# A change to a kernel

A Trainium2 kernel in raw Bass. Each change is traced through the code before it is run; then its result is given, and at the end why.

## The inputs

From the reference program:

~~~python
kernel_name = 'mk_metaformer_d2_conv_nhwc512_r4_a82363'
~~~

The reference program's inputs, by name, type and shape:

~~~text
x: float32 [16, 16, 16, 128]
L0_conv_Wq: float32 [128, 64]
L0_conv_bq: float32 [64]
L0_conv_Wk: float32 [128, 64]
L0_conv_bk: float32 [64]
L0_conv_Wv: float32 [128, 64]
L0_conv_bv: float32 [64]
L0_conv_Wr: float32 [64, 128]
L0_conv_br: float32 [128]
L0_ffn_Wg: float32 [128, 8]
L0_ffn_W1: float32 [8, 128, 512]
L0_ffn_b1: float32 [8, 512]
L0_ffn_W2: float32 [8, 512, 128]
L0_ffn_b2: float32 [8, 128]
L1_conv_kernel: float32 [3, 3, 16, 128]
L1_conv_bias: float32 [128]
L1_ffn_W1: float32 [512, 128]
L1_ffn_b1: float32 [512]
L1_ffn_W2: float32 [512, 512]
L1_ffn_b2: float32 [512]
L1_ffn_W3: float32 [128, 512]
L1_ffn_b3: float32 [128]
~~~

## The kernel

This version passes the check below. Parts that the changes do not touch are left out, as marked.

~~~python
from contextlib import ExitStack
import concourse.bass as bass
from concourse import mybir
F32 = mybir.dt.float32
F16 = mybir.dt.float16
BF16 = mybir.dt.bfloat16
ACT = mybir.ActivationFunctionType
ALU = mybir.AluOpType
AX = mybir.AxisListType
B, HW, C = 16, 16, 128
NPOS = HW * HW
TOK = B * NPOS
TILE = 512
IPT = TILE // NPOS
NT = TOK // TILE
PAIRS = NT // 2
QT = TILE // 128
DIM = 64
NE, HID = 8, 512
MC = HID // 128
TAPS = 9
PAD = HW + 2
STEPS = NPOS - 1
DT = 1.0 / STEPS
WSCALE = 256.0
NB = 2 * MC + 1
LN_CONV, LN_TOK = 1e-6, 1e-5
def build(nc, x, wkq, wv, wr, bkq, bv, br, wg, w1, b1, w2, b2, ck, cb, r1, r2, r3, rb, ident, iota, sel_e, sel_r, out):
    ctx = ExitStack()
    with ctx:
        def sb(name, shape, dt=F32):
            return ctx.enter_context(nc.sbuf_tensor(name, shape, dt))
        def sem(name):
            return ctx.enter_context(nc.semaphore(name))
        X = sb("X", [128, TOK])
        N = sb("N", [128, TOK])
        XT = sb("XT", [128, 2, QT, 128])
        ONES = sb("ONES", [128, 128])
        ID = sb("ID", [128, 128])
        D = sb("D", [128, 2, TILE])
        SQ = sb("SQ", [128, 2, TILE])
        SD = sb("SD", [128, 2, TILE])
        WKQ = sb("WKQ", [128, 128])
        WV = sb("WV", [128, DIM])
        WR = sb("WR", [DIM, 128])
        BKQ = sb("BKQ", [128, 1])
        BV = sb("BV", [DIM, 1])
        BR = sb("BR", [128, 1])
        KQ = sb("KQ", [128, 2, TILE])
        V = sb("V", [DIM, 2, TILE])
        TK = sb("TK", [128, 2, QT, 128])
        NM = sb("NM", [DIM, 2, 2 * IPT])
        SE = sb("SE", [DIM, 2, 2 * IPT])
        RP = sb("RP", [DIM, 2, IPT])
        GD = sb("GD", [DIM, 2, IPT, 128])
        OT = sb("OT", [DIM, 2, TILE])
        WG = sb("WG", [128, 128])
        LG = sb("LG", [128, 2, TILE])
        GP = sb("GP", [128, NT * QT, NE])
        GA = sb("GA", [128, NT * QT, NE])
        GO = sb("GO", [128, NT * QT, NE])
        GQ = sb("GQ", [128, NT * QT, NE])
        GR = sb("GR", [128, 8, NT * QT])
        IOTA = sb("IOTA", [128, NE])
        SS = sb("SS", [128, 2, QT, NE])
        ST = sb("ST", [NE, TOK])
        EPS = sb("EPS", [128, 2])
        SELE = sb("SELE", [NE, NE, 128])
        W1 = sb("W1", [128, NE, HID])
        B1 = sb("B1", [128, NE, MC])
        W2 = sb("W2", [128, NE, MC, 128])
        B2 = sb("B2", [NE, 128])
        G = sb("G", [128, 2, MC, TILE])
        CK = sb("CK", [128, TAPS, 128])
        CB = sb("CB", [128, 1])
        NP = sb("NP", [128, B, PAD, PAD])
        RH1, RL1 = sb("RH1", [128, MC, 128], F16), sb("RL1", [128, MC, 128], F16)
        RH2, RL2 = sb("RH2", [128, MC, MC, 128], F16), sb("RL2", [128, MC, MC, 128], F16)
        RH3, RL3 = sb("RH3", [128, MC, 128], F16), sb("RL3", [128, MC, 128], F16)
        RB = sb("RB", [NB, 5, 128])
        RBP = sb("RBP", [NB, 2, 128], BF16)
        BI = sb("BI", [128, 128], BF16)
        SELR = sb("SELR", [128, 3 * MC * B + B])
        SR = sb("SR", [128, 3 * MC * B + B], BF16)
        Z = sb("Z", [128, 2, B], F16)
        ZF = sb("ZF", [128, B])
        Y = sb("Y", [128, B])
        YA = sb("YA", [128, B])
        HA, HB = sb("HA", [128, MC, 2, B], F16), sb("HB", [128, MC, 2, B], F16)
        HAF, HBF = sb("HAF", [128, MC, B]), sb("HBF", [128, MC, B])
        HR = sb("HR", [128, MC, B])
        RW = G[:, :, :, :].rearrange("p a m n -> p (a m n)")
        R1F, R2F, R3F = RW[:, 0:512], RW[:, 512:2560], RW[:, 2560:3072]
        YS = N[:, :].rearrange("p (b s) -> p b s", b=B)
        PS = [ctx.enter_context(nc.psum_tensor(f"PS{i}", [128, 512], F32)) for i in range(8)]
        PA, PB = PS[0:2], PS[2:4]
# ... lines 97 to 103 left out
        ln_sd, ln_rec, ln_out = sem("ln_sd"), sem("ln_rec"), sem("ln_out")
# ... lines 105 to 110 left out
        np_zero, cv_y, cv_x = sem("np_zero"), sem("cv_y"), sem("cv_x")
        rk_split = sem("rk_split")
        rk_w, rk_z1, rk_zf, rk_z2, rk_y, rk_ya, rk_ys = (sem("rk_" + k) for k in ("w", "z1", "zf", "z2", "y", "ya", "ys"))
        rk_u, rk_a1, rk_af, rk_a2 = (sem("rk_" + k) for k in ("u", "a1", "af", "a2"))
        rk_v, rk_r, rk_b1, rk_bf, rk_b2, rk_k = (sem("rk_" + k) for k in ("v", "r", "b1", "bf", "b2", "k"))
        o_s, o_tr, o_c = sem("o_s"), sem("o_tr"), sem("o_c")
        o_out = [sem("o_out0"), sem("o_out1")]
        block = ctx.enter_context(nc.Block())
        def tile(i, par):
            return bass.ts(2 * i + par, TILE)
        def xblocks(dram, i, par):
            return dram[bass.ts(2 * i + par, TILE), :].rearrange("(q p) c -> p q c", p=128)
        WEIGHTS = [(ID[:, :], ident), (WKQ[:, :], wkq), (WV[:, :], wv), (WR[:, :], wr), (BKQ[:, :], bkq),
                   (BV[:, :], bv), (BR[:, :], br), (WG[:, 0:NE], wg), (B1[:, :, :], b1), (B2[:, :], b2),
                   (CB[:, :], cb), (IOTA[:, :], iota), (SELE[:, :, :], sel_e), (SELR[:, :], sel_r),
                   (RB[:, 0, :], rb), (W1[:, :, :], w1), (W2[:, :, :, :], w2), (R1F, r1), (R2F, r2), (R3F, r3)]
# ... lines 127 to 147 left out
        def _(gp):
            nc.gpsimd.memset(WG[:, :], 0.0).then_inc(ck_zero, 1)
            nc.gpsimd.memset(CK[:, :, :], 0.0).then_inc(ck_zero, 1)
            nc.gpsimd.memset(NP[:, :, :, :], 0.0).then_inc(np_zero, 1)
            gp.wait_ge(rk_y, 1)
            nc.gpsimd.tensor_copy(YS[:, :, 0], Y[:, :]).then_inc(rk_ys, 1)
            with gp.Fori(0, STEPS) as s:
                gp.wait_ge(rk_y, s + 2)
                nc.gpsimd.tensor_copy(YS[:, :, bass.ds(s + 1, 1)], Y[:, :].unsqueeze(2)).then_inc(rk_ys, 1)
        @block.tensor
        def _(pe):
            mm = nc.tensor.matmul
            def layer_norm(p):
                with pe.Fori(0, PAIRS) as i:
                    for par in range(2):
                        if p == 0:
                            pe.wait_ge(x_c, 2 * i + par + 1)
                        mm(PA[par][:, :], ONES[:, :], X[:, tile(i, par)], start=True, stop=True).then_inc(ln_mean, 1)
                    for par in range(2):
                        pe.wait_ge(ln_sq, NT * p + 2 * i + par + 1)
                        mm(PB[par][:, :], ONES[:, :], SQ[:, par], start=True, stop=True).then_inc(ln_var, 1)
# ... lines 169 to 176 left out
            pe.wait_ge(x_c, NT)
            layer_norm(0)
            with pe.Fori(0, PAIRS) as i:
                for par in range(2):
                    pe.wait_ge(ln_out, 2 * i + par + 1)
                    if par == 0:
                        pe.wait_ge(ln_sd, NT)
# ... lines 184 to 208 left out
            with pe.Fori(0, PAIRS) as i:
                for par in range(2):
                    pe.wait_ge(ln_out, NT + 2 * i + par + 1)
                    if par == 0:
                        pe.wait_ge(ln_sd, 2 * NT)
                    mm(PA[par][:, :], WG[:, :], N[:, tile(i, par)], start=True, stop=True).then_inc(g_l, 1)
                for par in range(2):
                    pe.wait_ge(g_lc, 2 * i + par + 1)
# ... lines 217 to 227 left out
            PH, PSC, PACC = PS[0:4], PS[4:6], PS[6]
# ... lines 229 to 231 left out
                def down(e):
                    for m in range(MC):
                        pe.wait_ge(mo_d, t * (NE * MC) + e * MC + m + 1)
                        mm(PACC[:, :], W2[:, e, m], G[:, e % 2, m], start=False,
                           stop=(e == NE - 1 and m == MC - 1)).then_inc(mo_w, 1)
# ... lines 237 to 259 left out
            FIRST = X[:, :].rearrange("p (b s) -> p b s", b=B)[:, :, 0]
# ... lines 261 to 263 left out
            PU, PV, PK = PS[4:6], PS[6:8], PS[0]
            S1, S2, S3 = SR[:, 0:64], SR[:, 64:192], SR[:, 192:208]
            def bias_u():
                for h in range(2):
                    mm(PU[h][:, 0:2 * B], BI[:, :], S1[:, bass.ts(h, 2 * B)], start=True, stop=False)
            pe.wait_ge(rk_w, 1)
            pe.wait_ge(cv_x, NT)
            bias_u()
            with pe.Fori(0, STEPS) as s:
                for j in range(4):
                    def half(h):
                        return 8 * s + 2 * j + h + 1
                    pe.wait_ge(rk_z1, 4 * s + j + 1)
                    for m in range(MC):
                        o = PU[m // 2][:, bass.ts(m % 2, B)]
                        mm(o, RH1[:, m], Z[:, 0], start=False, stop=False)
                        mm(o, RL1[:, m], Z[:, 0], start=False, stop=False)
                    pe.wait_ge(rk_z2, 4 * s + j + 1)
                    for m in range(MC):
                        t = mm(PU[m // 2][:, bass.ts(m % 2, B)], RH1[:, m], Z[:, 1], start=False, stop=(m % 2 == 1))
                        if m % 2:
                            t.then_inc(rk_u, 1)
                    for h in range(2):
                        mm(PV[h][:, 0:4 * B], BI[:, :], S2[:, bass.ts(h, 4 * B)], start=True, stop=False)
                    for kh in range(2):
                        pe.wait_ge(rk_a1, half(kh))
                        for m in range(MC):
                            for k in (2 * kh, 2 * kh + 1):
                                mm(PV[m // 2][:, 2 * B * (m % 2):2 * B * (m % 2) + B], RL2[:, k, m], HA[:, k, 0],
                                   start=False, stop=False)
                    pe.wait_ge(rk_a2, half(1))
                    for k in range(2):
                        for m in range(MC):
                            mm(PV[m // 2][:, bass.ts(m % 2, 2 * B)], RH2[:, k, m], HA[:, k], start=False, stop=False)
                    for m in range(MC):
                        for k in (2, 3):
                            t = mm(PV[m // 2][:, bass.ts(m % 2, 2 * B)], RH2[:, k, m], HA[:, k], start=False,
                                   stop=(m % 2 == 1 and k == 3))
                        if m % 2:
                            t.then_inc(rk_v, 1)
                    mm(PK[:, 0:B], BI[:, :], S3, start=True, stop=False)
                    bias_u()
                    for kh in range(2):
                        pe.wait_ge(rk_b1, half(kh))
                        for k in (2 * kh, 2 * kh + 1):
                            mm(PK[:, 0:B], RH3[:, k], HB[:, k, 0], start=False, stop=False)
                            mm(PK[:, 0:B], RL3[:, k], HB[:, k, 0], start=False, stop=False)
                    pe.wait_ge(rk_b2, half(1))
                    for k in range(MC):
                        t = mm(PK[:, 0:B], RH3[:, k], HB[:, k, 1], start=False, stop=(k == MC - 1))
                    t.then_inc(rk_k, 1)
            for h in range(2):
                mm(PU[h][:, 0:2 * B], BI[:, :], S1[:, bass.ts(h, 2 * B)], start=False, stop=True)
            with pe.Fori(0, PAIRS) as i:
                for par in range(2):
                    pe.wait_ge(o_s, 2 * i + par + 1)
                    for q in range(QT):
                        t = nc.tensor.transpose(PS[2 + par][:, bass.ts(q, 128)], SQ[:, par, bass.ts(q, 128)], ID[:, :])
# ... lines 322 to 324 left out
        def _(act):
            A = nc.scalar.activation
            def layer_norm(p, eps):
                with act.Fori(0, PAIRS) as i:
                    for par in range(2):
                        act.wait_ge(ln_dev, NT * p + 2 * i + par + 1)
                        A(SQ[:, par], D[:, par], ACT.Square).then_inc(ln_sq, 1)
                    for par in range(2):
                        act.wait_ge(ln_var, NT * p + 2 * i + par + 1)
                        A(SD[:, par], PB[par][:, :], ACT.Sqrt, bias=EPS[:, eps:eps + 1]).then_inc(ln_sd, 1)
# ... lines 335 to 340 left out
            with act.Fori(0, PAIRS) as i:
# ... lines 342 to 371 left out
            act.wait_ge(rk_w, 1)
# ... lines 373 to 385 left out
            PU = PS[4:6]
            with act.Fori(0, STEPS) as s:
                for j in range(4):
                    for h in range(2):
                        act.wait_ge(rk_u, 8 * s + 2 * j + h + 1)
                        src = PU[h][:, 0:2 * B].rearrange("p (m b) -> p m b", m=2)
                        A(HA[:, 2 * h:2 * h + 2, 0], src, ACT.Tanh, scale=1.0 / WSCALE).then_inc(rk_a1, 1)
                        A(HAF[:, 2 * h:2 * h + 2], src, ACT.Tanh, scale=1.0 / WSCALE).then_inc(rk_af, 1)
                    for h in range(2):
                        act.wait_ge(rk_r, 8 * s + 2 * j + h + 1)
                        src = HR[:, 2 * h:2 * h + 2]
                        A(HB[:, 2 * h:2 * h + 2, 0], src, ACT.Tanh, scale=1.0 / WSCALE).then_inc(rk_b1, 1)
                        A(HBF[:, 2 * h:2 * h + 2], src, ACT.Tanh, scale=1.0 / WSCALE).then_inc(rk_bf, 1)
            with act.Fori(0, PAIRS) as i:
                for par in range(2):
                    act.wait_ge(o_tr, 2 * i + par + 1)
                    if par == 0:
                        act.wait_ge(o_out[0], 16 * i)
                        act.wait_ge(o_out[1], 16 * i)
                    nc.scalar.copy(XT[:, par].rearrange("p q c -> p (q c)"), PS[2 + par][:, :]).then_inc(o_c, 1)
        @block.vector
        def _(dve):
            v = nc.vector
            TT, TS, STT = v.tensor_tensor, v.tensor_scalar, v.scalar_tensor_tensor
            def layer_norm(p):
                with dve.Fori(0, PAIRS) as i:
                    for par in range(2):
                        dve.wait_ge(ln_mean, NT * p + 2 * i + par + 1)
                        TT(D[:, par], X[:, tile(i, par)], PA[par][:, :], ALU.subtract).then_inc(ln_dev, 1)
                    for par in range(2):
                        dve.wait_ge(ln_sd, NT * p + 2 * i + par + 1)
                        v.reciprocal(SD[:, par], SD[:, par]).then_inc(ln_rec, 1)
                    for par in range(2):
                        dve.wait_ge(ln_rec, NT * p + 2 * i + par + 1)
                        if p == 2:
                            dst = NP[:, bass.ts(2 * i + par, IPT), 1:HW + 1, 1:HW + 1]
                            TT(dst, D[:, par].rearrange("p (b y x) -> p b y x", b=IPT, y=HW),
                               SD[:, par].rearrange("p (b y x) -> p b y x", b=IPT, y=HW), ALU.mult).then_inc(ln_out, 1)
                        else:
                            TT(N[:, tile(i, par)], D[:, par], SD[:, par], ALU.mult).then_inc(ln_out, 1)
                    dve.wait_ge(ln_out, NT * p + 2 * i + 2)
            v.memset(EPS[:, 0:1], LN_CONV)
            v.memset(EPS[:, 1:2], LN_TOK)
            v.memset(BI[:, :], 0.0)
# ... lines 430 to 433 left out
            PARTS = [(RH1, RL1, R1F, "p m n -> p (m n)"), (RH2, RL2, R2F, "p k m n -> p (k m n)"),
                     (RH3, RL3, R3F, "p m n -> p (m n)")]
            for hi, _lo, src, flat in PARTS:
                TS(hi[:].rearrange(flat), src, WSCALE, None, ALU.mult).then_inc(rk_split, 1)
            dve.wait_ge(rk_split, 3)
            for hi, lo, src, flat in PARTS:
                STT(lo[:].rearrange(flat), src, WSCALE, hi[:].rearrange(flat), ALU.mult, ALU.subtract).then_inc(rk_split, 1)
            v.tensor_copy(SR[:, :], SELR[:, :]).then_inc(rk_split, 1)
            TS(RB[:, 1], RB[:, 0], WSCALE, None, ALU.mult).then_inc(rk_split, 1)
            dve.wait_ge(rk_split, 8)
            v.tensor_copy(BI[0:NB, :], RB[:, 1]).then_inc(rk_split, 1)
            dve.wait_ge(rk_split, 9)
            TT(RB[:, 2], RB[:, 1], BI[0:NB, :], ALU.subtract).then_inc(rk_split, 1)
            dve.wait_ge(rk_split, 10)
            v.tensor_copy(RBP[:, 0], RB[:, 2]).then_inc(rk_split, 1)
            dve.wait_ge(rk_split, 11)
            v.tensor_copy(BI[32:32 + NB, :], RBP[:, 0])
            TT(RB[:, 3], RB[:, 2], RBP[:, 0], ALU.subtract).then_inc(rk_split, 1)
            dve.wait_ge(rk_split, 12)
            v.tensor_copy(BI[64:64 + NB, :], RB[:, 3]).then_inc(rk_w, 1)
# ... lines 454 to 484 left out
            def link(ins):
                links[0] += 1
                ins.then_inc(g_v, 1)
                dve.wait_ge(g_v, links[0])
            ALL = [128, NT * QT, NE]
            def wide(k):
                return GR[:, k].unsqueeze(2).to_broadcast(ALL)
            IO = IOTA[:, :].unsqueeze(1).to_broadcast(ALL)
# ... lines 493 to 535 left out
            FIRST = X[:, :].rearrange("p (b s) -> p b s", b=B)[:, :, 0]
# ... lines 537 to 541 left out
            TT(Z[:, 0], D[:, 0, 0:B], SD[:, 0, 0:B], ALU.mult).then_inc(rk_z1, 1)
            TT(Y[:, :], D[:, 0, 0:B], SD[:, 0, 0:B], ALU.mult).then_inc(rk_y, 1)
            dve.wait_ge(rk_y, 1)
            dve.wait_ge(rk_z1, 1)
            TT(Z[:, 1], Y[:, :], Z[:, 0], ALU.subtract).then_inc(rk_z2, 1)
            STAGE = [DT / 2, DT / 2, DT]
            WEIGHT = [DT / 6, DT / 3, DT / 3, DT / 6]
            PV, PK = PS[6:8], PS[0][:, 0:B]
            with dve.Fori(0, STEPS) as s:
                for j in range(4):
                    for h in range(2):
                        dve.wait_ge(rk_af, 8 * s + 2 * j + h + 1)
                        sl = slice(2 * h, 2 * h + 2)
                        TT(HA[:, sl, 1], HAF[:, sl], HA[:, sl, 0], ALU.subtract).then_inc(rk_a2, 1)
                    for h in range(2):
                        dve.wait_ge(rk_v, 8 * s + 2 * j + h + 1)
                        v.tensor_reduce(HR[:, 2 * h:2 * h + 2], PV[h][:, 0:4 * B].rearrange("p (m c b) -> p m b c", m=2, c=2),
                                        AX.X, ALU.add).then_inc(rk_r, 1)
                    for h in range(2):
                        dve.wait_ge(rk_bf, 8 * s + 2 * j + h + 1)
                        sl = slice(2 * h, 2 * h + 2)
                        TT(HB[:, sl, 1], HBF[:, sl], HB[:, sl, 0], ALU.subtract).then_inc(rk_b2, 1)
                    dve.wait_ge(rk_k, 4 * s + j + 1)
                    if j < 3:
                        STT(Z[:, 0], PK, STAGE[j] / WSCALE, Y[:, :], ALU.mult, ALU.add).then_inc(rk_z1, 1)
                        STT(ZF[:, :], PK, STAGE[j] / WSCALE, Y[:, :], ALU.mult, ALU.add).then_inc(rk_zf, 1)
                        dve.wait_ge(rk_zf, 3 * s + j + 1)
                        TT(Z[:, 1], ZF[:, :], Z[:, 0], ALU.subtract).then_inc(rk_z2, 1)
                        if j:
                            dve.wait_ge(rk_ya, 3 * s + j)
                        STT(YA[:, :], PK, WEIGHT[j] / WSCALE, (YA if j else Y)[:, :], ALU.mult, ALU.add).then_inc(rk_ya, 1)
                    else:
                        dve.wait_ge(rk_ya, 3 * s + 3)
                        STT(Z[:, 0], PK, WEIGHT[3] / WSCALE, YA[:, :], ALU.mult, ALU.add).then_inc(rk_z1, 1)
                        dve.wait_ge(rk_ys, s + 1)
                        STT(Y[:, :], PK, WEIGHT[3] / WSCALE, YA[:, :], ALU.mult, ALU.add).then_inc(rk_y, 1)
                        dve.wait_ge(rk_y, s + 2)
                        TT(Z[:, 1], Y[:, :], Z[:, 0], ALU.subtract).then_inc(rk_z2, 1)
# ... lines 580 to 584 left out
def kernel(**inputs):
# ... lines 586 to 590 left out
    sel_r = np.zeros((128, 3 * MC * B + B), np.float32)
    for part in range(3):
        for m in range(MC):
            sel_r[32 * part + m, m * B:(m + 1) * B] = 1
            sel_r[32 * part + MC + m, MC * B + 2 * m * B:MC * B + (2 * m + 1) * B] = 1
        sel_r[32 * part + 2 * MC, 3 * MC * B:] = 1
    sel_e = np.zeros((NE, NE, 128), np.float32)
    for e in range(NE):
        sel_e[e, e] = 1
    arrays = {
# ... lines 601 to 614 left out
        "rb": np.concatenate([f["L1_ffn_b1"].reshape(MC, 128), f["L1_ffn_b2"].reshape(MC, 128), f["L1_ffn_b3"][None]]),
        "ident": np.eye(128, dtype=np.float32),
        "iota": np.tile(np.arange(NE, dtype=np.float32), (128, 1)),
        "sel_e": sel_e, "sel_r": sel_r,
# ... lines 619 to 621 left out
    for name, a in arrays.items():
        feed[f"in_{name}"] = t(a)
        args.append(nc.dram_tensor(f"in_{name}", a.shape, mybir.dt.from_np(a.dtype), kind="ExternalInput").ap())
    args.append(nc.dram_tensor("out", (TOK, C), F32, kind="ExternalOutput").ap())
# ... lines 626 to 629 left out
~~~

## The check

Each version is built for the chip and then run in the instruction-level simulator with its race detector on. The run must end, and the outputs must be finite and agree with the reference within bounds. A version can fail by a data race, a semaphore race, a deadlock, NaN or inf, wrong values, a read of memory that it has not written, or a refusal by the build. The simulator fills memory that was never written with NaN and refuses most reads of bytes that still belong to an earlier tile. The race detector takes semaphore waits and drains, with what follows from them, as order. Queue order serves between TensorE's matmuls and transposes, except in the row-tile case below; on another engine it does not order a compute instruction's write after an earlier compute instruction's read, whatever the distance. It also counts as data races, when nothing orders them, two engines on one PSUM bank and 32-partition quadrant, reads included; two matmuls from different row tiles of one tiling mode into one bank and quadrant; and two Pool instructions in which different Q7 cores both read or both write the same 16 partitions, the cores being counted from each operand's start partition. A wait on an engine's compute instruction covers its earlier compute instructions. Most reads of SBUF or PSUM bytes last written under another tensor's name are refused, padding included.

## Change 1, to the kernel above

~~~diff
--- before.py
+++ after.py
@@ -22,10 +22,12 @@
 PAD = HW + 2
 STEPS = NPOS - 1
 DT = 1.0 / STEPS
-WSCALE = 256.0
-NB = 2 * MC + 1
+SCALE_V = 2.0 ** 8
+SCALE_U = 2.0 ** 16
+COEF = (DT / 2, DT, DT / 6)
+COEF_OF = (0, 0, 1, 2)
 LN_CONV, LN_TOK = 1e-6, 1e-5
-def build(nc, x, wkq, wv, wr, bkq, bv, br, wg, w1, b1, w2, b2, ck, cb, r1, r2, r3, rb, ident, iota, sel_e, sel_r, out):
+def build(nc, x, wkq, wv, wr, bkq, bv, br, wg, w1, b1, w2, b2, ck, cb, r1, r2, r3, r3n, rb1, rb2, rb3, ident, iota, sel_e, out):
     ctx = ExitStack()
     with ctx:
         def sb(name, shape, dt=F32):
@@ -46,16 +48,16 @@
         BKQ = sb("BKQ", [128, 1])
         BV = sb("BV", [DIM, 1])
         BR = sb("BR", [128, 1])
-        KQ = sb("KQ", [128, 2, TILE])
+        KQ = D
         V = sb("V", [DIM, 2, TILE])
-        TK = sb("TK", [128, 2, QT, 128])
+        TK = SQ[:, :, :].rearrange("p a (q c) -> p a q c", q=QT)
         NM = sb("NM", [DIM, 2, 2 * IPT])
         SE = sb("SE", [DIM, 2, 2 * IPT])
         RP = sb("RP", [DIM, 2, IPT])
         GD = sb("GD", [DIM, 2, IPT, 128])
-        OT = sb("OT", [DIM, 2, TILE])
+        OT = SD[0:DIM, :, :]
         WG = sb("WG", [128, 128])
-        LG = sb("LG", [128, 2, TILE])
+        LG = SQ
         GP = sb("GP", [128, NT * QT, NE])
         GA = sb("GA", [128, NT * QT, NE])
         GO = sb("GO", [128, NT * QT, NE])
@@ -74,25 +76,34 @@
         CK = sb("CK", [128, TAPS, 128])
         CB = sb("CB", [128, 1])
         NP = sb("NP", [128, B, PAD, PAD])
-        RH1, RL1 = sb("RH1", [128, MC, 128], F16), sb("RL1", [128, MC, 128], F16)
         RH2, RL2 = sb("RH2", [128, MC, MC, 128], F16), sb("RL2", [128, MC, MC, 128], F16)
         RH3, RL3 = sb("RH3", [128, MC, 128], F16), sb("RL3", [128, MC, 128], F16)
-        RB = sb("RB", [NB, 5, 128])
-        RBP = sb("RBP", [NB, 2, 128], BF16)
-        BI = sb("BI", [128, 128], BF16)
-        SELR = sb("SELR", [128, 3 * MC * B + B])
-        SR = sb("SR", [128, 3 * MC * B + B], BF16)
-        Z = sb("Z", [128, 2, B], F16)
-        ZF = sb("ZF", [128, B])
+        RHU = sb("RHU", [128, 3, MC, MC, 128], F16)
+        RLU = sb("RLU", [128, 3, MC, MC, 128], F16)
+        IDU, IDV = sb("IDU", [128, 128], BF16), sb("IDV", [128, 128], BF16)
+        RB1, RB2 = sb("RB1", [128, MC]), sb("RB2", [128, MC])
+        RB3, RB3D = sb("RB3", [128, 1]), sb("RB3D", [128, 1])
+        G0 = sb("G0", [128, MC])
+        CW = sb("CW", [128, MC, B])
+        CI = sb("CI", [128, 4, MC, 2, B], F16)
+        R1K = sb("R1K", [128, HID])
+        UI = sb("UI", [128, MC, 2, B], F16)
+        AI = sb("AI", [128, MC, 2, B], F16)
+        US = sb("US", [128, MC * B])
+        DA = sb("DA", [128, MC * B])
+        AS = sb("AS", [128, MC * B])
         Y = sb("Y", [128, B])
-        YA = sb("YA", [128, B])
+        YD = sb("YD", [128, B])
         HA, HB = sb("HA", [128, MC, 2, B], F16), sb("HB", [128, MC, 2, B], F16)
-        HAF, HBF = sb("HAF", [128, MC, B]), sb("HBF", [128, MC, B])
-        HR = sb("HR", [128, MC, B])
+        FA = sb("FA", [128, MC, B])
+        FB = sb("FB", [128, 4, MC, B])
+        HS, HT, HQ = (sb(n, [128, MC, B]) for n in ("HS", "HT", "HQ"))
+        HSS = sb("HSS", [128, MC, 2, B], F16)
         RW = G[:, :, :, :].rearrange("p a m n -> p (a m n)")
-        R1F, R2F, R3F = RW[:, 0:512], RW[:, 512:2560], RW[:, 2560:3072]
+        R1F, R2F, R3F, R3N = RW[:, 0:512], RW[:, 512:2560], RW[:, 2560:3072], RW[:, 3072:3584]
         YS = N[:, :].rearrange("p (b s) -> p b s", b=B)
-        PS = [ctx.enter_context(nc.psum_tensor(f"PS{i}", [128, 512], F32)) for i in range(8)]
+        PSUM = ctx.enter_context(nc.psum_tensor("PSUM", [128, 8, 512], F32))
+        PS = [PSUM[:, i] for i in range(8)]
         PA, PB = PS[0:2], PS[2:4]
         w_in = sem("w_in")
         x_in = [sem("x_in0"), sem("x_in1")]
@@ -109,10 +120,10 @@
         g_ss, g_st, g_sc = sem("g_ss"), sem("g_st"), sem("g_sc")
         mo_h, mo_g, mo_s, mo_d, mo_w, mo_acc, mo_x = (sem("mo_" + k) for k in ("h", "g", "s", "d", "w", "acc", "x"))
         np_zero, cv_y, cv_x = sem("np_zero"), sem("cv_y"), sem("cv_x")
-        rk_split = sem("rk_split")
-        rk_w, rk_z1, rk_zf, rk_z2, rk_y, rk_ya, rk_ys = (sem("rk_" + k) for k in ("w", "z1", "zf", "z2", "y", "ya", "ys"))
-        rk_u, rk_a1, rk_af, rk_a2 = (sem("rk_" + k) for k in ("u", "a1", "af", "a2"))
-        rk_v, rk_r, rk_b1, rk_bf, rk_b2, rk_k = (sem("rk_" + k) for k in ("v", "r", "b1", "bf", "b2", "k"))
+        rk_split, rk_13, rk_w = sem("rk_split"), sem("rk_13"), sem("rk_w")
+        rk_p, rk_r, rk_hi, rk_f, rk_lo = (sem("rk_" + k) for k in ("p", "r", "hi", "f", "lo"))
+        rk_ui, rk_ai, rk_us, rk_da, rk_as, rk_u0 = (sem("rk_" + k) for k in ("ui", "ai", "us", "da", "as", "u0"))
+        rk_hr, rk_hs, rk_hq, rk_k, rk_yd, rk_y, rk_ys = (sem("rk_" + k) for k in ("hr", "hs", "hq", "k", "yd", "y", "ys"))
         o_s, o_tr, o_c = sem("o_s"), sem("o_tr"), sem("o_c")
         o_out = [sem("o_out0"), sem("o_out1")]
         block = ctx.enter_context(nc.Block())
@@ -122,8 +133,10 @@
             return dram[bass.ts(2 * i + par, TILE), :].rearrange("(q p) c -> p q c", p=128)
         WEIGHTS = [(ID[:, :], ident), (WKQ[:, :], wkq), (WV[:, :], wv), (WR[:, :], wr), (BKQ[:, :], bkq),
                    (BV[:, :], bv), (BR[:, :], br), (WG[:, 0:NE], wg), (B1[:, :, :], b1), (B2[:, :], b2),
-                   (CB[:, :], cb), (IOTA[:, :], iota), (SELE[:, :, :], sel_e), (SELR[:, :], sel_r),
-                   (RB[:, 0, :], rb), (W1[:, :, :], w1), (W2[:, :, :, :], w2), (R1F, r1), (R2F, r2), (R3F, r3)]
+                   (CB[:, :], cb), (IOTA[:, :], iota), (SELE[:, :, :], sel_e), (RB1[:, :], rb1), (RB2[:, :], rb2),
+                   (RB3[:, :], rb3), (W1[:, :, :], w1), (W2[:, :, :, :], w2), (R1F, r1), (R2F, r2), (R3F, r3), (R3N, r3n)]
+        def count(s, j, layer, h):
+            return 16 * s + 4 * j + 2 * layer + h + 1
         @block.sync
         def _(sp):
             for par in range(2):
@@ -151,9 +164,25 @@
             nc.gpsimd.memset(NP[:, :, :, :], 0.0).then_inc(np_zero, 1)
             gp.wait_ge(rk_y, 1)
             nc.gpsimd.tensor_copy(YS[:, :, 0], Y[:, :]).then_inc(rk_ys, 1)
-            with gp.Fori(0, STEPS) as s:
-                gp.wait_ge(rk_y, s + 2)
-                nc.gpsimd.tensor_copy(YS[:, :, bass.ds(s + 1, 1)], Y[:, :].unsqueeze(2)).then_inc(rk_ys, 1)
+            g = nc.gpsimd
+            def stage_sum(s):
+                gp.wait_ge(rk_f, count(s, 3, 1, 1))
+                g.tensor_tensor(HS[:, :, :], FB[:, 0], FB[:, 3], ALU.add).then_inc(rk_hr, 1)
+                g.tensor_tensor(HT[:, :, :], FB[:, 1], FB[:, 2], ALU.add).then_inc(rk_hr, 1)
+                gp.wait_ge(rk_hr, 2 * s + 2)
+                g.tensor_tensor(HS[:, :, :], HS[:, :, :], HT[:, :, :], ALU.add).then_inc(rk_hq, 1)
+                gp.wait_ge(rk_hq, 3 * s + 1)
+                g.tensor_tensor(HQ[:, :, :], HS[:, :, :], HT[:, :, :], ALU.add).then_inc(rk_hq, 1)
+                g.tensor_tensor(HSS[:, :, 0], HS[:, :, :], HT[:, :, :], ALU.add).then_inc(rk_hq, 1)
+                gp.wait_ge(rk_hq, 3 * s + 3)
+                g.tensor_tensor(HSS[:, :, 1], HQ[:, :, :], HSS[:, :, 0], ALU.subtract).then_inc(rk_hs, 1)
+            stage_sum(0)
+            with gp.Fori(1, STEPS) as s:
+                gp.wait_ge(rk_y, s + 1)
+                g.tensor_copy(YS[:, :, bass.ds(s, 1)], Y[:, :].unsqueeze(2)).then_inc(rk_ys, 1)
+                stage_sum(s)
+            gp.wait_ge(rk_y, STEPS + 1)
+            g.tensor_copy(YS[:, :, STEPS], Y[:, :]).then_inc(rk_ys, 1)
         @block.tensor
         def _(pe):
             mm = nc.tensor.matmul
@@ -174,13 +203,19 @@
                     for q in range(QT):
                         t = nc.tensor.transpose(PA[par][:, bass.ts(q, 128)], XT[:, par, q], ID[:, :])
                     t.then_inc(x_tr, 1)
+            for k in range(MC):
+                mm(PS[4 + k], R3N[:, bass.ts(k, 128)], R1F, start=True, stop=True)
             pe.wait_ge(x_c, NT)
+            for m in range(MC):
+                t = mm(PA[0][:, m:m + 1], R1F[:, bass.ts(m, 128)], RB3[:, :], start=(m == 0), stop=(m == MC - 1))
+            t.then_inc(rk_13, 1)
+            pe.wait_ge(rk_w, 1)
             layer_norm(0)
             with pe.Fori(0, PAIRS) as i:
                 for par in range(2):
                     pe.wait_ge(ln_out, 2 * i + par + 1)
                     if par == 0:
-                        pe.wait_ge(ln_sd, NT)
+                        pe.wait_ge(ln_out, NT)
                     mm(PA[par][:, :], WKQ[:, :], N[:, tile(i, par)], start=True, stop=True)
                     mm(PB[par][0:DIM, :], WV[:, :], N[:, tile(i, par)], start=True, stop=True).then_inc(at_p, 1)
                 for par in range(2):
@@ -210,7 +245,7 @@
                 for par in range(2):
                     pe.wait_ge(ln_out, NT + 2 * i + par + 1)
                     if par == 0:
-                        pe.wait_ge(ln_sd, 2 * NT)
+                        pe.wait_ge(ln_out, 2 * NT)
                     mm(PA[par][:, :], WG[:, :], N[:, tile(i, par)], start=True, stop=True).then_inc(g_l, 1)
                 for par in range(2):
                     pe.wait_ge(g_lc, 2 * i + par + 1)
@@ -261,70 +296,80 @@
             mm(PA[0][:, 0:B], ONES[:, :], FIRST, start=True, stop=True).then_inc(ln_mean, 1)
             pe.wait_ge(ln_sq, 3 * NT + 1)
             mm(PB[0][:, 0:B], ONES[:, :], SQ[:, 0, 0:B], start=True, stop=True).then_inc(ln_var, 1)
-            PU, PV, PK = PS[4:6], PS[6:8], PS[0]
-            S1, S2, S3 = SR[:, 0:64], SR[:, 64:192], SR[:, 192:208]
-            def bias_u():
+            pe.wait_ge(rk_y, 1)
+            for m in range(MC):
+                t = mm(PS[6][:, bass.ts(m, B)], R1K[:, bass.ts(m, 128)], Y[:, :], start=(m == 0), stop=(m == MC - 1))
+            t.then_inc(rk_u0, 1)
+            PP, PK = PS[0:2], PS[4]
+            W = 2 * 2 * B
+            def inject(ident, what, start):
                 for h in range(2):
-                    mm(PU[h][:, 0:2 * B], BI[:, :], S1[:, bass.ts(h, 2 * B)], start=True, stop=False)
-            pe.wait_ge(rk_w, 1)
-            pe.wait_ge(cv_x, NT)
-            bias_u()
-            with pe.Fori(0, STEPS) as s:
+                    mm(PP[h][:, 0:W], ident[:, :], what[:, 2 * h:2 * h + 2], start=start, stop=False)
+            def layer(s, j, lay, hi, lo, src, late):
+                for kh in range(2):
+                    pe.wait_ge(rk_hi, count(s, j, lay, kh))
+                    for m in range(MC):
+                        for k in (2 * kh, 2 * kh + 1):
+                            mm(PP[m // 2][:, 2 * B * (m % 2):2 * B * (m % 2) + B], lo[:, k, m], src[:, k, 0],
+                               start=False, stop=False)
+                late()
+                pe.wait_ge(rk_lo, count(s, j, lay, 0))
+                for k in (0, 1):
+                    for m in range(MC):
+                        mm(PP[m // 2][:, bass.ts(m % 2, 2 * B)], hi[:, k, m], src[:, k], start=False, stop=False)
+                pe.wait_ge(rk_lo, count(s, j, lay, 1))
+                for m in range(MC):
+                    for k in (2, 3):
+                        t = mm(PP[m // 2][:, bass.ts(m % 2, 2 * B)], hi[:, k, m], src[:, k], start=False,
+                               stop=(m % 2 == 1 and k == 3))
+                    if m % 2:
+                        t.then_inc(rk_p, 1)
+            def state_product():
+                for k in range(MC):
+                    mm(PK[:, 0:B], RH3[:, k], HSS[:, k, 0], start=(k == 0), stop=False)
+                    mm(PK[:, 0:B], RL3[:, k], HSS[:, k, 0], start=False, stop=False)
+                for k in range(MC):
+                    t = mm(PK[:, 0:B], RH3[:, k], HSS[:, k, 1], start=False, stop=(k == MC - 1))
+                t.then_inc(rk_k, 1)
+            def step(s, first):
                 for j in range(4):
-                    def half(h):
-                        return 8 * s + 2 * j + h + 1
-                    pe.wait_ge(rk_z1, 4 * s + j + 1)
-                    for m in range(MC):
-                        o = PU[m // 2][:, bass.ts(m % 2, B)]
-                        mm(o, RH1[:, m], Z[:, 0], start=False, stop=False)
-                        mm(o, RL1[:, m], Z[:, 0], start=False, stop=False)
-                    pe.wait_ge(rk_z2, 4 * s + j + 1)
-                    for m in range(MC):
-                        t = mm(PU[m // 2][:, bass.ts(m % 2, B)], RH1[:, m], Z[:, 1], start=False, stop=(m % 2 == 1))
-                        if m % 2:
-                            t.then_inc(rk_u, 1)
-                    for h in range(2):
-                        mm(PV[h][:, 0:4 * B], BI[:, :], S2[:, bass.ts(h, 4 * B)], start=True, stop=False)
-                    for kh in range(2):
-                        pe.wait_ge(rk_a1, half(kh))
-                        for m in range(MC):
-                            for k in (2 * kh, 2 * kh + 1):
-                                mm(PV[m // 2][:, 2 * B * (m % 2):2 * B * (m % 2) + B], RL2[:, k, m], HA[:, k, 0],
-                                   start=False, stop=False)
-                    pe.wait_ge(rk_a2, half(1))
-                    for k in range(2):
-                        for m in range(MC):
-                            mm(PV[m // 2][:, bass.ts(m % 2, 2 * B)], RH2[:, k, m], HA[:, k], start=False, stop=False)
-                    for m in range(MC):
-                        for k in (2, 3):
-                            t = mm(PV[m // 2][:, bass.ts(m % 2, 2 * B)], RH2[:, k, m], HA[:, k], start=False,
-                                   stop=(m % 2 == 1 and k == 3))
-                        if m % 2:
-                            t.then_inc(rk_v, 1)
-                    mm(PK[:, 0:B], BI[:, :], S3, start=True, stop=False)
-                    bias_u()
-                    for kh in range(2):
-                        pe.wait_ge(rk_b1, half(kh))
-                        for k in (2 * kh, 2 * kh + 1):
-                            mm(PK[:, 0:B], RH3[:, k], HB[:, k, 0], start=False, stop=False)
-                            mm(PK[:, 0:B], RL3[:, k], HB[:, k, 0], start=False, stop=False)
-                    pe.wait_ge(rk_b2, half(1))
-                    for k in range(MC):
-                        t = mm(PK[:, 0:B], RH3[:, k], HB[:, k, 1], start=False, stop=(k == MC - 1))
-                    t.then_inc(rk_k, 1)
+                    pe.wait_ge(rk_r, count(s, j, 0, 1))
+                    inject(IDV, CI[:, 3], True)
+                    layer(s, j, 0, RH2, RL2, HA, lambda: None)
+                    pe.wait_ge(rk_r, count(s, j, 1, 1))
+                    inject(IDU, CI[:, COEF_OF[j]], True)
+                    if j < 3:
+                        if j == 0:
+                            pe.wait_ge(rk_ui, s + 1)
+                        inject(IDU, UI, False)
+                    if j == 1 and not first:
+                        pe.wait_ge(rk_hs, s)
+                        state_product()
+                    def late(j=j):
+                        if j == 3:
+                            pe.wait_ge(rk_ai, s + 1)
+                            inject(IDU, AI, False)
+                    layer(s, j, 1, RHU[:, COEF_OF[j]], RLU[:, COEF_OF[j]], HB, late)
+            pe.wait_ge(rk_ai, 1)
             for h in range(2):
-                mm(PU[h][:, 0:2 * B], BI[:, :], S1[:, bass.ts(h, 2 * B)], start=False, stop=True)
+                mm(PP[h][:, 0:W], IDU[:, :], AI[:, 2 * h:2 * h + 2], start=True, stop=True).then_inc(rk_p, 1)
+            step(0, True)
+            with pe.Fori(1, STEPS) as s:
+                step(s, False)
+            pe.wait_ge(rk_hs, STEPS)
+            state_product()
             with pe.Fori(0, PAIRS) as i:
                 for par in range(2):
                     pe.wait_ge(o_s, 2 * i + par + 1)
                     for q in range(QT):
-                        t = nc.tensor.transpose(PS[2 + par][:, bass.ts(q, 128)], SQ[:, par, bass.ts(q, 128)], ID[:, :])
+                        t = nc.tensor.transpose(PS[5 + par][:, bass.ts(q, 128)], SQ[:, par, bass.ts(q, 128)], ID[:, :])
                     t.then_inc(o_tr, 1)
                 pe.wait_ge(o_c, 2 * i + 2)
         @block.scalar
         def _(act):
             A = nc.scalar.activation
             def layer_norm(p, eps):
+                nc.scalar.preload_act_table_set("sqrt_and_others")
                 with act.Fori(0, PAIRS) as i:
                     for par in range(2):
                         act.wait_ge(ln_dev, NT * p + 2 * i + par + 1)
@@ -338,6 +383,7 @@
                     nc.scalar.copy(X[:, tile(i, par)], PA[par][:, :]).then_inc(x_c, 1)
             act.wait_ge(consts, 1)
             layer_norm(0, 0)
+            nc.scalar.preload_act_table_set("exp_and_others")
             with act.Fori(0, PAIRS) as i:
                 for par in range(2):
                     act.wait_ge(at_p, 2 * i + par + 1)
@@ -369,6 +415,7 @@
                 for par in range(2):
                     act.wait_ge(g_st, 2 * i + par + 1)
                     nc.scalar.copy(ST[:, tile(i, par)], PA[par][0:NE, :]).then_inc(g_sc, 1)
+            nc.scalar.preload_act_table_set("gelu_and_others")
             act.wait_ge(rk_w, 1)
             with act.Fori(0, NT) as t:
                 for e in range(NE):
@@ -383,26 +430,26 @@
             A(SQ[:, 0, 0:B], D[:, 0, 0:B], ACT.Square).then_inc(ln_sq, 1)
             act.wait_ge(ln_var, 3 * NT + 1)
             A(SD[:, 0, 0:B], PB[0][:, 0:B], ACT.Sqrt, bias=EPS[:, 1:2]).then_inc(ln_sd, 1)
-            PU = PS[4:6]
-            with act.Fori(0, STEPS) as s:
+            nc.scalar.preload_act_table_set("gelu_and_others")
+            def step(s, first):
                 for j in range(4):
-                    for h in range(2):
-                        act.wait_ge(rk_u, 8 * s + 2 * j + h + 1)
-                        src = PU[h][:, 0:2 * B].rearrange("p (m b) -> p m b", m=2)
-                        A(HA[:, 2 * h:2 * h + 2, 0], src, ACT.Tanh, scale=1.0 / WSCALE).then_inc(rk_a1, 1)
-                        A(HAF[:, 2 * h:2 * h + 2], src, ACT.Tanh, scale=1.0 / WSCALE).then_inc(rk_af, 1)
-                    for h in range(2):
-                        act.wait_ge(rk_r, 8 * s + 2 * j + h + 1)
-                        src = HR[:, 2 * h:2 * h + 2]
-                        A(HB[:, 2 * h:2 * h + 2, 0], src, ACT.Tanh, scale=1.0 / WSCALE).then_inc(rk_b1, 1)
-                        A(HBF[:, 2 * h:2 * h + 2], src, ACT.Tanh, scale=1.0 / WSCALE).then_inc(rk_bf, 1)
+                    for lay, hi, f, scale in ((0, HA, FA, SCALE_U), (1, HB, FB[:, j], SCALE_V)):
+                        if j == 0 and lay == 1 and not first:
+                            act.wait_ge(rk_hr, 2 * s)
+                        for h in range(2):
+                            act.wait_ge(rk_r, count(s, j, lay, h))
+                            src = PSUM[:, 2 + h, 0:2 * B].rearrange("p (m b) -> p m b", m=2)
+                            A(hi[:, 2 * h:2 * h + 2, 0], src, ACT.Tanh, scale=1.0 / scale).then_inc(rk_hi, 1)
+                            A(f[:, 2 * h:2 * h + 2], src, ACT.Tanh, scale=1.0 / scale).then_inc(rk_f, 1)
+            step(0, True)
+            with act.Fori(1, STEPS) as s:
+                step(s, False)
             with act.Fori(0, PAIRS) as i:
                 for par in range(2):
                     act.wait_ge(o_tr, 2 * i + par + 1)
-                    if par == 0:
-                        act.wait_ge(o_out[0], 16 * i)
-                        act.wait_ge(o_out[1], 16 * i)
-                    nc.scalar.copy(XT[:, par].rearrange("p q c -> p (q c)"), PS[2 + par][:, :]).then_inc(o_c, 1)
+                    nc.scalar.copy(XT[:, par].rearrange("p q c -> p (q c)"), PS[5 + par][:, :]).then_inc(o_c, 1)
+                act.wait_ge(o_out[0], 16 * i + 16)
+                act.wait_ge(o_out[1], 16 * i + 16)
         @block.vector
         def _(dve):
             v = nc.vector
@@ -426,31 +473,37 @@
                     dve.wait_ge(ln_out, NT * p + 2 * i + 2)
             v.memset(EPS[:, 0:1], LN_CONV)
             v.memset(EPS[:, 1:2], LN_TOK)
-            v.memset(BI[:, :], 0.0)
             v.memset(GD[:, :, :, :], 0.0)
             v.memset(ONES[:, :], 1.0 / C).then_inc(consts, 1)
             dve.wait_ge(w_in, 16 * len(WEIGHTS))
             dve.wait_ge(consts, 1)
-            PARTS = [(RH1, RL1, R1F, "p m n -> p (m n)"), (RH2, RL2, R2F, "p k m n -> p (k m n)"),
-                     (RH3, RL3, R3F, "p m n -> p (m n)")]
-            for hi, _lo, src, flat in PARTS:
-                TS(hi[:].rearrange(flat), src, WSCALE, None, ALU.mult).then_inc(rk_split, 1)
-            dve.wait_ge(rk_split, 3)
-            for hi, lo, src, flat in PARTS:
-                STT(lo[:].rearrange(flat), src, WSCALE, hi[:].rearrange(flat), ALU.mult, ALU.subtract).then_inc(rk_split, 1)
-            v.tensor_copy(SR[:, :], SELR[:, :]).then_inc(rk_split, 1)
-            TS(RB[:, 1], RB[:, 0], WSCALE, None, ALU.mult).then_inc(rk_split, 1)
-            dve.wait_ge(rk_split, 8)
-            v.tensor_copy(BI[0:NB, :], RB[:, 1]).then_inc(rk_split, 1)
-            dve.wait_ge(rk_split, 9)
-            TT(RB[:, 2], RB[:, 1], BI[0:NB, :], ALU.subtract).then_inc(rk_split, 1)
-            dve.wait_ge(rk_split, 10)
-            v.tensor_copy(RBP[:, 0], RB[:, 2]).then_inc(rk_split, 1)
-            dve.wait_ge(rk_split, 11)
-            v.tensor_copy(BI[32:32 + NB, :], RBP[:, 0])
-            TT(RB[:, 3], RB[:, 2], RBP[:, 0], ALU.subtract).then_inc(rk_split, 1)
-            dve.wait_ge(rk_split, 12)
-            v.tensor_copy(BI[64:64 + NB, :], RB[:, 3]).then_inc(rk_w, 1)
+            flat2, flat3 = "p k m n -> p (k m n)", "p m n -> p (m n)"
+            PARTS = [(RH2[:].rearrange(flat2), RL2[:].rearrange(flat2), R2F, SCALE_V),
+                     (RH3[:].rearrange(flat3), RL3[:].rearrange(flat3), R3F, SCALE_V)]
+            dve.wait_ge(rk_13, 1)
+            for c in range(3):
+                PARTS.append((RHU[:, c], RLU[:, c], PSUM[:, 4:8].rearrange("p k (m n) -> p k m n", m=MC), SCALE_U * COEF[c]))
+            for hi, _lo, src, scale in PARTS:
+                TS(hi, src, scale, None, ALU.mult).then_inc(rk_split, 1)
+            dve.wait_ge(rk_split, 5)
+            for hi, lo, src, scale in PARTS:
+                for k in range(MC) if len(lo.shape) == 4 else (slice(None),):
+                    STT(lo[:, k], src[:, k], scale, hi[:, k], ALU.mult, ALU.subtract)
+            v.tensor_copy(R1K[:, :], R1F)
+            TS(IDU[:, :], ID[:, :], SCALE_U, None, ALU.mult)
+            TS(IDV[:, :], ID[:, :], SCALE_V, None, ALU.mult)
+            TS(RB3D[:, :], RB3[:, :], DT, None, ALU.mult)
+            v.tensor_copy(G0[:, :], PA[0][:, 0:MC]).then_inc(rk_split, 1)
+            dve.wait_ge(rk_split, 6)
+            for n in range(4):
+                src = (G0 if n < 3 else RB2)[:, :].unsqueeze(2).to_broadcast([128, MC, B])
+                TS(CW[:, :, :], src, COEF[n] if n < 3 else 1.0, None, ALU.mult).then_inc(rk_split, 1)
+                dve.wait_ge(rk_split, 7 + 3 * n)
+                v.tensor_copy(CI[:, n, :, 0], CW[:, :, :]).then_inc(rk_split, 1)
+                dve.wait_ge(rk_split, 8 + 3 * n)
+                TT(CI[:, n, :, 1], CW[:, :, :], CI[:, n, :, 0], ALU.subtract).then_inc(rk_split, 1)
+                dve.wait_ge(rk_split, 9 + 3 * n)
+            v.memset(YD[:, :], 0.0).then_inc(rk_w, 1)
             layer_norm(0)
             with dve.Fori(0, PAIRS) as i:
                 for par in range(2):
@@ -539,44 +592,68 @@
             dve.wait_ge(ln_sd, 3 * NT + 1)
             v.reciprocal(SD[:, 0, 0:B], SD[:, 0, 0:B]).then_inc(ln_rec, 1)
             dve.wait_ge(ln_rec, 3 * NT + 1)
-            TT(Z[:, 0], D[:, 0, 0:B], SD[:, 0, 0:B], ALU.mult).then_inc(rk_z1, 1)
             TT(Y[:, :], D[:, 0, 0:B], SD[:, 0, 0:B], ALU.mult).then_inc(rk_y, 1)
-            dve.wait_ge(rk_y, 1)
-            dve.wait_ge(rk_z1, 1)
-            TT(Z[:, 1], Y[:, :], Z[:, 0], ALU.subtract).then_inc(rk_z2, 1)
-            STAGE = [DT / 2, DT / 2, DT]
-            WEIGHT = [DT / 6, DT / 3, DT / 3, DT / 6]
-            PV, PK = PS[6:8], PS[0][:, 0:B]
-            with dve.Fori(0, STEPS) as s:
+            dve.wait_ge(rk_u0, 1)
+            TT(US[:, :].rearrange("p (m b) -> p m b", m=MC), PS[6][:, 0:MC * B].rearrange("p (m b) -> p m b", m=MC),
+               RB1[:, :].unsqueeze(2).to_broadcast([128, MC, B]), ALU.add).then_inc(rk_us, 1)
+            dve.wait_ge(rk_us, 1)
+            US3 = US[:, :].rearrange("p (m b) -> p m b", m=MC)
+            AS3 = AS[:, :].rearrange("p (m b) -> p m b", m=MC)
+            v.tensor_copy(AI[:, :, 0], US3).then_inc(rk_us, 1)
+            dve.wait_ge(rk_us, 2)
+            TT(AI[:, :, 1], US3, AI[:, :, 0], ALU.subtract).then_inc(rk_ai, 1)
+            HALF = [PSUM[:, 2, 0:2 * B], PSUM[:, 3, 0:2 * B]]
+            BOTH = PSUM[:, 2:4, 0:2 * B]
+            def two(a):
+                return a[:, :].rearrange("p (h n) -> p h n", h=2)
+            def step(s, first):
                 for j in range(4):
-                    for h in range(2):
-                        dve.wait_ge(rk_af, 8 * s + 2 * j + h + 1)
-                        sl = slice(2 * h, 2 * h + 2)
-                        TT(HA[:, sl, 1], HAF[:, sl], HA[:, sl, 0], ALU.subtract).then_inc(rk_a2, 1)
-                    for h in range(2):
-                        dve.wait_ge(rk_v, 8 * s + 2 * j + h + 1)
-                        v.tensor_reduce(HR[:, 2 * h:2 * h + 2], PV[h][:, 0:4 * B].rearrange("p (m c b) -> p m b c", m=2, c=2),
-                                        AX.X, ALU.add).then_inc(rk_r, 1)
-                    for h in range(2):
-                        dve.wait_ge(rk_bf, 8 * s + 2 * j + h + 1)
-                        sl = slice(2 * h, 2 * h + 2)
-                        TT(HB[:, sl, 1], HBF[:, sl], HB[:, sl, 0], ALU.subtract).then_inc(rk_b2, 1)
-                    dve.wait_ge(rk_k, 4 * s + j + 1)
-                    if j < 3:
-                        STT(Z[:, 0], PK, STAGE[j] / WSCALE, Y[:, :], ALU.mult, ALU.add).then_inc(rk_z1, 1)
-                        STT(ZF[:, :], PK, STAGE[j] / WSCALE, Y[:, :], ALU.mult, ALU.add).then_inc(rk_zf, 1)
-                        dve.wait_ge(rk_zf, 3 * s + j + 1)
-                        TT(Z[:, 1], ZF[:, :], Z[:, 0], ALU.subtract).then_inc(rk_z2, 1)
-                        if j:
-                            dve.wait_ge(rk_ya, 3 * s + j)
-                        STT(YA[:, :], PK, WEIGHT[j] / WSCALE, (YA if j else Y)[:, :], ALU.mult, ALU.add).then_inc(rk_ya, 1)
-                    else:
-                        dve.wait_ge(rk_ya, 3 * s + 3)
-                        STT(Z[:, 0], PK, WEIGHT[3] / WSCALE, YA[:, :], ALU.mult, ALU.add).then_inc(rk_z1, 1)
-                        dve.wait_ge(rk_ys, s + 1)
-                        STT(Y[:, :], PK, WEIGHT[3] / WSCALE, YA[:, :], ALU.mult, ALU.add).then_inc(rk_y, 1)
-                        dve.wait_ge(rk_y, s + 2)
-                        TT(Z[:, 1], Y[:, :], Z[:, 0], ALU.subtract).then_inc(rk_z2, 1)
+                    for lay, hi, f in ((0, HA, FA), (1, HB, FB[:, j])):
+                        for h in range(2):
+                            dve.wait_ge(rk_p, count(s, j, lay, h))
+                            v.tensor_reduce(HALF[h].rearrange("p (m b) -> p m b", m=2),
+                                            PS[h][:, 0:4 * B].rearrange("p (m c b) -> p m b c", m=2, c=2),
+                                            AX.X, ALU.add).then_inc(rk_r, 1)
+                        if lay == 0:
+                            dve.wait_ge(rk_r, count(s, j, 0, 1))
+                            if j == 0:
+                                v.tensor_copy(two(US), BOTH).then_inc(rk_us, 1)
+                            elif j == 1:
+                                STT(two(DA), two(US), -4.0, BOTH, ALU.mult, ALU.add).then_inc(rk_da, 1)
+                            elif j == 2:
+                                dve.wait_ge(rk_da, 3 * s + 1)
+                                STT(two(DA), BOTH, 2.0, two(DA), ALU.mult, ALU.add).then_inc(rk_da, 1)
+                            else:
+                                dve.wait_ge(rk_da, 3 * s + 2)
+                                TT(two(DA), BOTH, two(DA), ALU.add).then_inc(rk_da, 1)
+                                dve.wait_ge(rk_da, 3 * s + 3)
+                                STT(AS[:, :], DA[:, :], 1.0 / 3.0, US[:, :], ALU.mult, ALU.add).then_inc(rk_as, 1)
+                        for h in range(2):
+                            dve.wait_ge(rk_f, count(s, j, lay, h))
+                            sl = slice(2 * h, 2 * h + 2)
+                            TT(hi[:, sl, 1], f[:, sl], hi[:, sl, 0], ALU.subtract).then_inc(rk_lo, 1)
+                        if lay == 0 and j == 0:
+                            dve.wait_ge(rk_us, 2 * s + 3)
+                            TS(UI[:, :, 0], US3, 1.0 / SCALE_U, None, ALU.mult).then_inc(rk_us, 1)
+                            dve.wait_ge(rk_us, 2 * s + 4)
+                            STT(UI[:, :, 1], US3, 1.0 / SCALE_U, UI[:, :, 0], ALU.mult, ALU.subtract).then_inc(rk_ui, 1)
+                        if lay == 0 and j == 3:
+                            dve.wait_ge(rk_as, 2 * s + 1)
+                            TS(AI[:, :, 0], AS3, 1.0 / SCALE_U, None, ALU.mult).then_inc(rk_as, 1)
+                            dve.wait_ge(rk_as, 2 * s + 2)
+                            STT(AI[:, :, 1], AS3, 1.0 / SCALE_U, AI[:, :, 0], ALU.mult, ALU.subtract).then_inc(rk_ai, 1)
+                        if lay == 0 and j == 2 and not first:
+                            state(s)
+            def state(s):
+                dve.wait_ge(rk_k, s)
+                TS(YD[:, :], PS[4][:, 0:B], DT / 6 / SCALE_V, RB3D[:, :], ALU.mult, ALU.add).then_inc(rk_yd, 1)
+                dve.wait_ge(rk_yd, s)
+                dve.wait_ge(rk_ys, s)
+                TT(Y[:, :], Y[:, :], YD[:, :], ALU.add).then_inc(rk_y, 1)
+            step(0, True)
+            with dve.Fori(1, STEPS) as s:
+                step(s, False)
+            state(STEPS)
             dve.wait_ge(rk_ys, STEPS + 1)
             with dve.Fori(0, PAIRS) as i:
                 for par in range(2):
@@ -588,12 +665,6 @@
     from concourse.bass_utils import run_bass_kernel_spmd
     f = {k: np.asarray(a) for k, a in inputs.items()}
     t = np.ascontiguousarray
-    sel_r = np.zeros((128, 3 * MC * B + B), np.float32)
-    for part in range(3):
-        for m in range(MC):
-            sel_r[32 * part + m, m * B:(m + 1) * B] = 1
-            sel_r[32 * part + MC + m, MC * B + 2 * m * B:MC * B + (2 * m + 1) * B] = 1
-        sel_r[32 * part + 2 * MC, 3 * MC * B:] = 1
     sel_e = np.zeros((NE, NE, 128), np.float32)
     for e in range(NE):
         sel_e[e, e] = 1
@@ -612,10 +683,11 @@
         "r1": f["L1_ffn_W1"].T,
         "r2": f["L1_ffn_W2"].T.reshape(MC, 128, HID).transpose(1, 0, 2).reshape(128, MC * HID),
         "r3": f["L1_ffn_W3"].T.reshape(MC, 128, C).transpose(1, 0, 2).reshape(128, MC * C),
-        "rb": np.concatenate([f["L1_ffn_b1"].reshape(MC, 128), f["L1_ffn_b2"].reshape(MC, 128), f["L1_ffn_b3"][None]]),
+        "r3n": f["L1_ffn_W3"],
+        "rb1": f["L1_ffn_b1"].reshape(MC, 128).T, "rb2": f["L1_ffn_b2"].reshape(MC, 128).T, "rb3": f["L1_ffn_b3"][:, None],
         "ident": np.eye(128, dtype=np.float32),
         "iota": np.tile(np.arange(NE, dtype=np.float32), (128, 1)),
-        "sel_e": sel_e, "sel_r": sel_r,
+        "sel_e": sel_e,
     }
     nc = bacc.Bacc("TRN2", target_bir_lowering=False, num_devices=1)
     feed, args = {}, []
~~~

### Trace

1. The hunks, in order.
   - Constants: `SCALE_V`, `SCALE_U`, `COEF`, `COEF_OF` replace `WSCALE`.
   - Buffers: `KQ`, `TK`, `OT` and `LG` become views of `D`, `SQ`, `SD` and `SQ`. RK buffers are replaced by `RHU`, `RLU`, `CI`, `UI`, `AI`, `US`, `DA`, `AS`, `FB`, `HSS` and others. One tensor `PSUM` holds the 8 banks.
   - Semaphores are renewed and `count` is added; weights gain `R3N`, `rb1..3`.
   - Pool: `stage_sum` and `YS` copies.
   - PE: weight product into banks 4-7, `rk_13`, a wait on `rk_w`, LN waits moved to `ln_out`, new recurrence on banks 0, 1 and 4, final transposes in banks 5 and 6.
   - ACT: table preloads, Tanh reading banks 2 and 3, output waits moved.
   - DVE: new split preparation, reduces from banks 0/1 into 2/3, running sums, `state`.
   - Host arrays.

2. Space. Removed: `KQ`, `TK`, `OT`, `LG` at 4 KiB each and small RK items. Added: `RHU` and `RLU` at 12 KiB each, `R1K` 2 KiB, `CI` 1 KiB, a few small ones. The large items (`X`, `N`, `ST`, `W1`, `W2`, `G` at 16 KiB each, `NP` 20.25 KiB) with all the rest come to about 196 KiB. The Trainium skill's SBUF page gives about 208 KiB usable, so the margin exceeds 5 KiB. `R3N` ends at column 3584 of `G`'s 4096.

3. Preparation. Does `RHU` hold the right product? `mm(PS[4 + k], R3N[:, bass.ts(k, 128)], R1F, ...)` gives, at row k' and column n, the sum over c of W3[c,k'] and W1[n,c]: the transpose of W1·W3, as `hi[:, k, m]` needs for lhsT. `rk_13` on a later matmul covers these. The bias columns in `PA[0]` use `start=(m == 0)`, and the other columns overwrite since their bits are clear. DVE waits `rk_13`, PE then waits `rk_w` before `layer_norm(0)` reuses bank 0. `rk_split`: 5 from the `TS` loop, 6 from `G0`, then three per n: waits 7, 8, 9 up to 16, 17, 18. `CW` is rewritten only after the wait on its last reader. These close.

4. Aliases. `KQ = D` is safe only once layer norm has read `D`; the PE's new wait `ln_out >= NT` before the first attention matmul supplies that at entry. The attention and gating bodies that use `TK`, `OT` and `LG` are left out, so their inner ordering stays unjudged.

5. Arithmetic of the recurrence. With u1, u2 and u3 the stage pre-activations, `DA` becomes -4·u0+u1+2·u2+u3, and `AS` = DA/3 + u0 equals u0 + DT/6·(k1+2k2+2k3). The last stage adds DT/6·k4 through `COEF_OF[3]` = 2. `IDU` at 65536 is exact in BF16, and `UI`/`AI` are divided back by `SCALE_U`. The values agree with RK4.

6. Counts, first trip s=0, j=0. The seed matmuls of `AI` raise `rk_p` to 1 and 2 = `count(0,0,0,h)`. The two reduces raise `rk_r` to 1 and 2. PE waits `rk_r >= 2` before `inject(IDV, CI[:, 3], True)`, so banks 0 and 1 have been read. Layer 0 raises `rk_p` to 3 and 4 = `count(0,0,1,h)`, and layer 1 to 5 and 6 = `count(0,1,0,h)`. At s=100, j=2, layer 1 the waits are 1611 and 1612, which continue the same sequence. `rk_hi`, `rk_f` and `rk_lo` each get one increment per half.

7. Pool and state loops, deadlock question. At step s, `state(s)` needs `rk_k >= s`, from the product at j=1 of step s, which needs `rk_hs >= s`, from `stage_sum(s-1)`. That needs only `rk_f` of step s-1 and `rk_y >= s`. No cycle. Last: products for s=1..254 plus the tail give `rk_k` = 255 for `state(255)`; `rk_y` reaches 256 = STEPS+1; `rk_ys` is 1+254+1 = 256. `FB` is rewritten after ACT's `rk_hr >= 2 * s`; `HS`, `HT`, `HQ` and `HSS` are reused after waits on later Pool work. This closes at `pe.wait_ge(rk_hs, STEPS)`.

8. PSUM banks in the recurrence. PE writes 0, 1 and 4; DVE reads 0 and 1 and writes 2 and 3. Who else touches 2 and 3? ACT reads them:
   `act.wait_ge(rk_r, count(s, j, lay, h))`
   `src = PSUM[:, 2 + h, 0:2 * B]...`
   and DVE reads both for its running sums:
   `BOTH = PSUM[:, 2:4, 0:2 * B]`
   `dve.wait_ge(rk_r, count(s, j, 0, 1))`
   `v.tensor_copy(two(US), BOTH).then_inc(rk_us, 1)`.
   Is there an order between the ACT reads and this DVE read? At s=0, j=0, ACT may start on bank 2 at `rk_r` = 1 and on bank 3 at 2. DVE issues its copy at `rk_r` = 2, its own increment. ACT waits on neither `rk_us` nor anything else after the copy.

9. Could a later wait order them? DVE's next wait on ACT is `dve.wait_ge(rk_f, count(s, j, lay, h))`, which follows the `BOTH` read in program order, so it cannot hold that read back. The PE waits between do not help: ACT's next wait on `rk_r` is for layer 1, after both its layer-0 reads. The two reads of all 128 partitions in banks 2 and 3 are therefore unordered. The skill's PSUM page says ScalarE read against VectorE read in one bank and quadrant raises `PSUM_COLLISION`, with wrong data for readers; the check counts reads too. The same pair recurs at j=1, 2, 3 through the `STT` and `TT` with `BOTH`.

10. Rest. Does the reduce into bank 2 hit ACT's earlier reads? The layer-1 reduce waits `rk_p`, which follows PE's wait on `rk_lo`, after DVE's `rk_f` waits, so those close. `YD`, `Y` and bank 4 are rewritten only after PE and Pool waits that descend from their readers. The STT operands take one PSUM input each, which is legal. Transposes in banks 5 and 6 are read by ACT after `o_tr`. The Trainium skill does not say whether `gelu_and_others` includes Tanh; that remains open.

11. Weighing. The bookkeeping of counts, the algebra and the buffer reuse hold. The unordered reads of banks 2 and 3 by ACT and DVE occur at the first stage of the first RK step, on every schedule, and no semaphore separates them. The forecast is a data race of the PSUM-bank kind. A fault hidden in the left-out attention or gating lines would be met earlier, but nothing printed shows one.

Verdict before the run: it fails with a data race (chance of passing: 5 in 100).

### Result

The version failed with a data race.

~~~text
PsumBankConflict: PSUM bank conflict (core 0): DVE READ(PSUM) and the earlier Activation READ(PSUM) both use PSUM bank 2, partitions 0-31, and nothing orders them: the earlier instruction is Activation instruction #397 and engine DVE is only synchronized with Activation instructions through #395.
Prior Instruction I-1943 : ACT Activation out=[dt.float32@FA_set:[[64, 128], [1, 32]]] in=[dt.float32@PSUM_set+1024:[[4096, 128], [1, 32]], 0, 0.0000152587890625, 0] func=ActivationFunctionType.Tanh  update:S[rk_f]++1
Current Instruction I-2691 : DVE TensorCopy wait:S[rk_r]>=2 out=[dt.float32@US_set:[[64, 128], [1, 64]]] in=[dt.float32@PSUM_set+1024:[[4096, 128], [512, 2], [1, 32]]]  update:S[rk_us]++1
~~~

## Trying a fix

Steps 8 and 9 found it: the DVE copy into `US` that waits `rk_r>=2` reads banks 2 and 3 beside Activation #397, the bank 2 Tanh into `FA`. DVE must wait `rk_f` for both halves first, before the `rk_lo` increments that cover its `BOTH` read for PE.

~~~diff
--- before.py
+++ after.py
@@ -617,4 +617,5 @@
                         if lay == 0:
                             dve.wait_ge(rk_r, count(s, j, 0, 1))
+                            dve.wait_ge(rk_f, count(s, j, 0, 1))
                             if j == 0:
                                 v.tensor_copy(two(US), BOTH).then_inc(rk_us, 1)
~~~

The `rk_f` wait covers all four layer-0 Tanh reads before each of the four `BOTH` reads, and ACT reads the banks again only after a layer-1 `rk_r`. ACT needs only increments already issued, so no deadlock arises. Every `BOTH` read still precedes the `rk_lo` increments, which order the next reduce behind it. No count or space changes. The risk left is a later fault in the recurrence or the output that this race hid. Chance of passing: 85 in 100.

The patched version passed the check.

The run confirms the added `rk_f` wait under the check; no chip ran the patched version. It cures the fault. The kept `rk_r` wait is redundant beside it. Given up: the first half's subtraction into `hi` may no longer precede the second half's Tanhs. `pe.wait_ge(rk_ai, s + 1)` lags by one, since the seed made 1 and step s makes s + 2; the layer-1 `rk_hi` waits, which PE meets before `late()`, protect it, because they follow DVE's layer-1 reduces and so its `AI` writes. A count of s + 2 would be clearer.

## Why change 1 failed

Deciding rule: two engines may not use one PSUM bank and 32-partition quadrant unordered, reads included. The check states it, and the skill's PUSM page's measurements agree. Before the change, in the recurrence, ACT alone read banks 4 and 5, DVE alone read banks 6 and 7, and the second Tanh pair read `HR` in SBUF.

A chip can be harmed: the PSUM page measured ScalarE-read with VectorE-read raising `PSUM_COLLISION` and mostly wrong data when they overlap. Whether these two overlap on a chip was not run.

The trace in hindsight. Steps 8 and 9 decided it.

Step 7 is false in "`HS`, `HT`, `HQ` and `HSS` are reused after waits on later Pool work": Pool never waits on `rk_hs`, which the last reader of `HQ` raises. `HQ` is protected through `pe.wait_ge(rk_hs, s)`, `rk_k`, DVE's `rk_y` and Pool's `gp.wait_ge(rk_y, s + 1)`. `HSS`, read by PE, is protected by the same chain from the `rk_k` product on. The conclusion stands.

Step 4 left the attention and gating aliases unjudged, on left-out lines; the patched version passed with them in place. Step 10's doubt about `gelu_and_others` met no failure in that run, which says nothing of a chip.

To carry over. When a change gives one PSUM bank a second reading engine, check that semaphore waits or drains, or what follows from them, order the two engines' reads wherever they touch the same 32-partition quadrant, and not merely each reader against the writer.
